# Scan phase: the delta·u product moved from Vector to GpSimd with a single buffer, and the softplus and z read-out steps regrouped on Scalar

A Trainium2 kernel in raw Bass, reviewed for correctness before it was run.

## The reference

~~~python
import numpy as np
import jax
import jax.numpy as jnp
def _softmax(x, axis=-1):
    return jax.nn.softmax(x, axis=axis)
def _gelu(x):
    return jax.nn.gelu(x, approximate=True)
def _silu(x):
    return jax.nn.silu(x)
def _sigmoid(x):
    return jax.nn.sigmoid(x)
def _layernorm(x, axis=-1, eps=1e-05):
    m = jnp.mean(x, axis=axis, keepdims=True)
    v = jnp.var(x, axis=axis, keepdims=True)
    return (x - m) / jnp.sqrt(v + eps)
def _scatter_add(tgt, idx, src, axis=0):
    return tgt.at[idx].add(src)
def _segment_sum(src, seg, n):
    return jax.ops.segment_sum(src, seg, n)
kernel_name = 'mk_cond_seq_d1_seqx_r2_ef6715'
def setup_inputs(seed: int=0):
    np.random.seed(seed)
    _w = jnp.asarray
    def _rec_inputs():
        import jax
        import jax.numpy as jnp
        _rk = jax.random.key(seed)
        x = -0.0005207 + 1.001 * jax.random.normal(jax.random.fold_in(_rk, 1), (4, 1024, 512), jnp.float32)
        _lenS = 1024 - jax.random.randint(jax.random.fold_in(_rk, 7), (4,), 0, max(1, 1024 // 4) + 1, jnp.int32)
        _lenS2 = 1024 - jax.random.randint(jax.random.fold_in(_rk, 8), (4,), 0, max(1, 1024 // 4) + 1, jnp.int32)
        cond_2048 = 0.0061147 + 1.02565 * jax.random.normal(jax.random.fold_in(_rk, 11), (4, 1024), jnp.float32)
        cond_1024 = 0.00786388 + 1.0143 * jax.random.normal(jax.random.fold_in(_rk, 12), (4, 512), jnp.float32)
        return (x, cond_2048, cond_1024)
    x, cond_2048, cond_1024 = _rec_inputs()
    def _L0_cond_setup():
        import jax, jax.numpy as jnp
        import numpy as np
        B, S, D, E, N, R = (2, 512, 512, 1024, 16, 64)
        EPS = 1e-05
        def _ln(x, g, b):
            m = jnp.mean(x, -1, keepdims=True)
            v = jnp.mean((x - m) ** 2, -1, keepdims=True)
            return (x - m) * jax.lax.rsqrt(v + EPS) * g + b
        def _ssm(u, Wdbc, Wdt, bdt, Alog, Dp):
            dbc = jnp.einsum('bse,re->bsr', u, Wdbc)
            dlt, Bm, Cm = jnp.split(dbc, [R, R + N], axis=-1)
            delta = jax.nn.softplus(jnp.einsum('bsr,er->bse', dlt, Wdt) + bdt)
            A = -jnp.exp(Alog)
            dA = jnp.exp(delta[..., None] * A)
            dBu = delta[..., None] * Bm[:, :, None, :] * u[..., None]
            def step(h, xs):
                dA_t, dBu_t, C_t = xs
                h = dA_t * h + dBu_t
                y = jnp.einsum('ben,bn->be', h, C_t)
                return (h, y)
            h0 = jnp.zeros((u.shape[0], u.shape[2], N), u.dtype)
            _, ys = jax.lax.scan(step, h0, (dA.swapaxes(0, 1), dBu.swapaxes(0, 1), Cm.swapaxes(0, 1)))
            return ys.swapaxes(0, 1) + u * Dp
        key = jax.random.key(seed)
        ks = jax.random.split(key, 16)
        f = lambda k, sh, s=0.02: jax.random.normal(k, sh, jnp.float32) * s
        Alog = jnp.log(jnp.tile(jnp.arange(1, N + 1, dtype=jnp.float32), (E, 1)))
        return dict(x=f(ks[0], (B, S, D), 1.0), c=f(ks[1], (B, 2 * D), 1.0), w=f(ks[2], (B, D), 1.0), norm1_g=jnp.ones((D,)), norm1_b=jnp.zeros((D,)), norm2_g=jnp.ones((D,)), norm2_b=jnp.zeros((D,)), Wx=f(ks[3], (E, D)), bx=jnp.zeros((E,)), Wz=f(ks[4], (E, D)), bz=jnp.zeros((E,)), Wf=f(ks[5], (D, E)), bf=jnp.zeros((D,)), Wada=f(ks[6], (3 * D, 2 * D)), bada=jnp.zeros((3 * D,)), Wc1=f(ks[7], (E, E)), bc1=jnp.zeros((E,)), Wc2=f(ks[8], (E, E)), bc2=jnp.zeros((E,)), Wdbc1=f(ks[9], (R + 2 * N, E)), Wdt1=f(ks[10], (E, R)), bdt1=jnp.zeros((E,)), Alog1=Alog, Dp1=jnp.ones((E,)), Wdbc2=f(ks[11], (R + 2 * N, E)), Wdt2=f(ks[12], (E, R)), bdt2=jnp.zeros((E,)), Alog2=Alog, Dp2=jnp.ones((E,)))
    _L0_cond_all = _L0_cond_setup()
    _L0_cond_in = {k: v for k, v in _L0_cond_all.items() if k in ('norm1_g', 'norm1_b', 'norm2_g', 'norm2_b', 'Wx', 'bx', 'Wz', 'bz', 'Wf', 'bf', 'Wada', 'bada', 'Wc1', 'bc1', 'Wc2', 'bc2', 'Wdbc1', 'Wdt1', 'bdt1', 'Alog1', 'Dp1', 'Wdbc2', 'Wdt2', 'bdt2', 'Alog2', 'Dp2')}
    del _L0_cond_all
    return {'x': x, 'cond_2048': cond_2048, 'cond_1024': cond_1024, 'L0_cond_norm1_g': _L0_cond_in['norm1_g'], 'L0_cond_norm1_b': _L0_cond_in['norm1_b'], 'L0_cond_norm2_g': _L0_cond_in['norm2_g'], 'L0_cond_norm2_b': _L0_cond_in['norm2_b'], 'L0_cond_Wx': _L0_cond_in['Wx'], 'L0_cond_bx': _L0_cond_in['bx'], 'L0_cond_Wz': _L0_cond_in['Wz'], 'L0_cond_bz': _L0_cond_in['bz'], 'L0_cond_Wf': _L0_cond_in['Wf'], 'L0_cond_bf': _L0_cond_in['bf'], 'L0_cond_Wada': _L0_cond_in['Wada'], 'L0_cond_bada': _L0_cond_in['bada'], 'L0_cond_Wc1': _L0_cond_in['Wc1'], 'L0_cond_bc1': _L0_cond_in['bc1'], 'L0_cond_Wc2': _L0_cond_in['Wc2'], 'L0_cond_bc2': _L0_cond_in['bc2'], 'L0_cond_Wdbc1': _L0_cond_in['Wdbc1'], 'L0_cond_Wdt1': _L0_cond_in['Wdt1'], 'L0_cond_bdt1': _L0_cond_in['bdt1'], 'L0_cond_Alog1': _L0_cond_in['Alog1'], 'L0_cond_Dp1': _L0_cond_in['Dp1'], 'L0_cond_Wdbc2': _L0_cond_in['Wdbc2'], 'L0_cond_Wdt2': _L0_cond_in['Wdt2'], 'L0_cond_bdt2': _L0_cond_in['bdt2'], 'L0_cond_Alog2': _L0_cond_in['Alog2'], 'L0_cond_Dp2': _L0_cond_in['Dp2']}
def reference(x, cond_2048, cond_1024, L0_cond_norm1_g, L0_cond_norm1_b, L0_cond_norm2_g, L0_cond_norm2_b, L0_cond_Wx, L0_cond_bx, L0_cond_Wz, L0_cond_bz, L0_cond_Wf, L0_cond_bf, L0_cond_Wada, L0_cond_bada, L0_cond_Wc1, L0_cond_bc1, L0_cond_Wc2, L0_cond_bc2, L0_cond_Wdbc1, L0_cond_Wdt1, L0_cond_bdt1, L0_cond_Alog1, L0_cond_Dp1, L0_cond_Wdbc2, L0_cond_Wdt2, L0_cond_bdt2, L0_cond_Alog2, L0_cond_Dp2):
    import jax
    import jax.numpy as jnp
    def _L0_cond_ref(x, c, w, norm1_g, norm1_b, norm2_g, norm2_b, Wx, bx, Wz, bz, Wf, bf, Wada, bada, Wc1, bc1, Wc2, bc2, Wdbc1, Wdt1, bdt1, Alog1, Dp1, Wdbc2, Wdt2, bdt2, Alog2, Dp2):
        import jax, jax.numpy as jnp
        import numpy as np
        B, S, D, E, N, R = (2, 512, 512, 1024, 16, 64)
        EPS = 1e-05
        def _ln(x, g, b):
            m = jnp.mean(x, -1, keepdims=True)
            v = jnp.mean((x - m) ** 2, -1, keepdims=True)
            return (x - m) * jax.lax.rsqrt(v + EPS) * g + b
        def _ssm(u, Wdbc, Wdt, bdt, Alog, Dp):
            dbc = jnp.einsum('bse,re->bsr', u, Wdbc)
            dlt, Bm, Cm = jnp.split(dbc, [R, R + N], axis=-1)
            delta = jax.nn.softplus(jnp.einsum('bsr,er->bse', dlt, Wdt) + bdt)
            A = -jnp.exp(Alog)
            dA = jnp.exp(delta[..., None] * A)
            dBu = delta[..., None] * Bm[:, :, None, :] * u[..., None]
            def step(h, xs):
                dA_t, dBu_t, C_t = xs
                h = dA_t * h + dBu_t
                y = jnp.einsum('ben,bn->be', h, C_t)
                return (h, y)
            h0 = jnp.zeros((u.shape[0], u.shape[2], N), u.dtype)
            _, ys = jax.lax.scan(step, h0, (dA.swapaxes(0, 1), dBu.swapaxes(0, 1), Cm.swapaxes(0, 1)))
            return ys.swapaxes(0, 1) + u * Dp
        ada = jax.nn.silu(c) @ Wada.T + bada
        shift, scale, gate = jnp.split(ada, 3, axis=1)
        x_ssm = _ln(x, norm1_g, norm1_b)
        x_ssm = x_ssm * (1.0 + scale[:, None, :]) + shift[:, None, :]
        skip = x_ssm
        x_ssm = _ln(x_ssm, norm2_g, norm2_b)
        mz = jnp.einsum('bsd,ed->bse', x_ssm, Wz) + bz
        mx = jnp.einsum('bsd,ed->bse', x_ssm, Wx) + bx
        act_mx = jax.nn.silu(mx)
        z1 = jnp.einsum('bse,fe->bsf', mz, Wc1) + bc1
        z1 = _ssm(z1, Wdbc1, Wdt1, bdt1, Alog1, Dp1)
        y1 = act_mx * z1
        z2 = jnp.einsum('bse,fe->bsf', mz, Wc2) + bc2
        z2 = jnp.flip(z2, axis=1)
        z2 = _ssm(z2, Wdbc2, Wdt2, bdt2, Alog2, Dp2)
        z2 = jnp.flip(z2, axis=1)
        y2 = act_mx * z2
        out = jnp.einsum('bse,de->bsd', y1 + y2, Wf) + bf + skip
        return x + gate[:, None, :] * out
    x = _L0_cond_ref(x, cond_2048, cond_1024, L0_cond_norm1_g, L0_cond_norm1_b, L0_cond_norm2_g, L0_cond_norm2_b, L0_cond_Wx, L0_cond_bx, L0_cond_Wz, L0_cond_bz, L0_cond_Wf, L0_cond_bf, L0_cond_Wada, L0_cond_bada, L0_cond_Wc1, L0_cond_bc1, L0_cond_Wc2, L0_cond_bc2, L0_cond_Wdbc1, L0_cond_Wdt1, L0_cond_bdt1, L0_cond_Alog1, L0_cond_Dp1, L0_cond_Wdbc2, L0_cond_Wdt2, L0_cond_bdt2, L0_cond_Alog2, L0_cond_Dp2)
    return x
_drawn_inputs = setup_inputs
def setup_inputs(seed=0):
    import zlib
    import numpy as np
    out = dict(_drawn_inputs(seed))
    spreads = {'L0_cond_norm1_g': (1.0, 0.2),
     'L0_cond_norm1_b': (0.0, 0.1),
     'L0_cond_norm2_g': (1.0, 0.2),
     'L0_cond_norm2_b': (0.0, 0.1),
     'L0_cond_bx': (0.0, 0.1),
     'L0_cond_bz': (0.0, 0.1),
     'L0_cond_bf': (0.0, 0.1),
     'L0_cond_bada': (0.0, 0.1),
     'L0_cond_bc1': (0.0, 0.1),
     'L0_cond_bc2': (0.0, 0.1),
     'L0_cond_bdt1': (0.0, 0.1),
     'L0_cond_Dp1': (1.0, 0.2),
     'L0_cond_bdt2': (0.0, 0.1),
     'L0_cond_Dp2': (1.0, 0.2)}
    factors = {}
    for name, (base, spread) in spreads.items():
        noise = np.random.default_rng([zlib.crc32(name.encode()), seed]).standard_normal(out[name].shape)
        drawn = base * np.exp(spread * noise) if base else spread * noise
        out[name] = jnp.asarray(drawn.astype(out[name].dtype))
    for name, factor in factors.items():
        out[name] = (out[name] * factor).astype(out[name].dtype)
    return out
~~~

## The kernel before

This version passed the check below.

Parts that the change does not touch are left out, as marked.

~~~python
import concourse.bass as bass
from concourse import mybir
from contextlib import ExitStack
fp32 = mybir.dt.float32
ALU = mybir.AluOpType
ACT = mybir.ActivationFunctionType
B, S, D, E, N, R = 4, 1024, 512, 1024, 16, 64
P = 128
TC = 512
NC = B * S // TC
DT = D // P
ET = E // P
KE = E // P
TB = TC // P
NG = 4
GR = N // NG
RD = R + 2 * N
SEGS = 4
HALF = [0, 1, 1, 0]
UPB = SEGS * ET
LOW = -40.0
EPS = 1e-5
PA, PBZ, PBD, PDP, PBX, NP_ = 0, N, N + 1, N + 2, N + 3, N + 4
# ... lines 24 to 45 left out
def setup_kernel(nc, t, scratch):
    with ExitStack() as ctx:
        def sb(name, shape):
            return ctx.enter_context(nc.sbuf_tensor(name, shape, fp32))
        def sem(name):
            return ctx.enter_context(nc.semaphore(name))
# ... lines 52 to 66 left out
        bfb = sb("bfb", [P, D])
        par = sb("par", [P, 2, ET, NP_])
        rows = sb("rows", [B, 6, D])
        ct = sb("ct", [P, KE * B])
# ... lines 71 to 81 left out
        ps = [ctx.enter_context(nc.psum_tensor(f"ps{i}", [P, TC], fp32)) for i in range(8)]
# ... lines 83 to 101 left out
        NF = 2 * ET
        @block.sync
        def _(sp):
# ... lines 105 to 109 left out
            sp.dma_start(wdbc[:], t["wdbcT"]).then_inc(fold_in, 16)
            sp.dma_start(par[:], t["par"]).then_inc(fold_in, 16)
            for n, name in enumerate(("g2", "b2", "bgate")):
                sp.dma_start(cols[:, n, :], t[name]).then_inc(cols_in, 16)
# ... lines 114 to 134 left out
            sp.wait_ge(bcz_ready, NF)
            sp.dma_start(scratch["par"].rearrange("f p n -> p f n"),
                         par[:].rearrange("p a e n -> p (a e) n")).then_inc(par_out, 16)
            for c in range(NC):
                for r in ([c, NC] if c == NC - 2 else [c]):
# ... lines 140 to 148 left out
            for j in range(2):
                sp.wait_ge(wcz_out[j], 16 * NF // 2)
                sp.wait_ge(xnt_out[j], 16 * (NC // 2 + (1 if j == 0 else 0)))
                sp.wait_ge(dbo_out[j], 32 * (NC + 1))
        @block.gpsimd
        def _(pool):
            nc.gpsimd.memset(mhalf[:], -0.5)
            nc.gpsimd.memset(ident[:], 0.0).then_inc(id_ready, 1)
            pool.wait_ge(id_ready, 1)
            nc.gpsimd.affine_select(out=ident[:], in_=ident[:], compare_op=ALU.not_equal, fill=1.0, base=0,
                                    pattern=[[-1, P]], channel_multiplier=1).then_inc(id_ready, 1)
            for k in range(2):
                pool.dma_start(xin[:, k], t["x"][k]).then_inc(x_in[k], 16)
            pool.wait_ge(gs_in, 16)
            pool.wait_ge(cols_in, 64)
            with pool.Fori(0, NC // 2) as b:
                for k in range(2):
                    c = 2 * b + k
                    for half in range(2):
                        pool.wait_ge(ve_ready, 2 * c + half + 1)
                        nc.gpsimd.tensor_tensor(rs[:], ve[:], mhalf[:], ALU.pow).then_inc(rs_ready, 1)
                        if half == 0:
                            for j in range(TB):
                                pool.wait_ge(n1_ready, TB * c + j + 1)
                                nc.gpsimd.tensor_tensor(xin[:, k, j, :], xin[:, k, j, :], shift[:],
                                                        ALU.add).then_inc(x1_ready, 1)
                    pool.wait_ge(x1_ready, TB * c + TB)
                    pool.wait_ge(xsk_out, 16 * c)
                    for j in range(TB):
                        last = nc.gpsimd.tensor_tensor(xsk[:, j, :], xin[:, k, j, :], bfb[:], ALU.add)
                    last.then_inc(xsk_ready, 1)
                    pool.wait_ge(xsk_ready, c + 1)
                    pool.dma_start(scratch["xs"][c], xsk[:]).then_inc(xsk_out, 16)
                    pool.wait_ge(n2_ready, TB * (c + 1))
                    pool.dma_start(xin[:, k], t["x"][c + 2]).then_inc(x_in[k], 16)
            for k in range(2):
                pool.wait_ge(x_in[k], 16 * (NC // 2 + 1))
            pool.wait_ge(xsk_out, 16 * NC)
        @block.scalar
        def _(act):
# ... lines 189 to 192 left out
            act.wait_ge(cc_step, 2)
            nc.scalar.activation(cc[:], cc[:], ACT.Ln, bias=1.0).then_inc(cc_step, 1)
            act.wait_ge(cc_step, 3)
            nc.scalar.activation(cc[:], cc[:], ACT.Exp, scale=-1.0).then_inc(cc_step, 1)
            act.wait_ge(fold_in, 64)
            nc.scalar.activation(par[:, :, :, PA:PA + N].rearrange("p a e n -> p (a e) n"),
                                 par[:, :, :, PA:PA + N].rearrange("p a e n -> p (a e) n"),
                                 ACT.Exp).then_inc(par_ready, 1)
            for f in range(NF + 1):
                if f < NF:
# ... lines 203 to 206 left out
                    act.wait_ge(bias_mm, f + 1)
                    bcz = par[:, f // ET, f % ET, PBZ:PBZ + 1]
                    nc.scalar.activation(bcz, ps[4][:, f:f + 1], ACT.Identity, bias=bcz).then_inc(bcz_ready, 1)
                if f >= 1:
                    act.wait_ge(wczt_mm, f)
# ... lines 212 to 215 left out
            for c in range(NC):
# ... lines 217 to 219 left out
                for d in range(DT):
                    act.wait_ge(xnt_mm, DT * c + d + 1)
                    nc.scalar.activation(xnt[:, c % 2, d, :], ps[d][:], ACT.Identity, scale=cols[:, 0, d:d + 1],
                                         bias=cols[:, 1, d:d + 1]).then_inc(xnt_ready, 1)
        @block.vector
        def _(dve):
            dve.wait_ge(c_in, 16)
            nc.vector.tensor_scalar(cc[:], ct[:], LOW, None, ALU.max).then_inc(cc_step, 1)
            dve.wait_ge(cc_step, 4)
            nc.vector.tensor_tensor(ct[:], ct[:], cc[:], ALU.mult).then_inc(silu_ready, 1)
            dve.wait_ge(par_ready, 1)
            nc.vector.tensor_scalar(par[:, :, :, PA:PA + N].rearrange("p a e n -> p (a e) n"),
                                    par[:, :, :, PA:PA + N].rearrange("p a e n -> p (a e) n"),
                                    -1.0, None, ALU.mult).then_inc(par_ready, 1)
            dve.wait_ge(ada_mm, 3)
            dve.wait_ge(rows_in, 64)
# ... lines 236 to 238 left out
            dve.wait_ge(row_step, 2)
            nc.vector.tensor_tensor(rows[:, 4, :], rows[:, 0, :], rows[:, 3, :], ALU.mult)
            nc.vector.tensor_tensor(rows[:, 1, :], rows[:, 1, :], rows[:, 3, :], ALU.mult).then_inc(row_step, 1)
            dve.wait_ge(row_step, 3)
            nc.vector.tensor_tensor(rows[:, 5, :], rows[:, 1, :], rows[:, 2, :], ALU.add).then_inc(row_step, 1)
# ... lines 244 to 248 left out
            def normalise(c, b, k):
                for half in range(2):
# ... lines 251 to 263 left out
                    for j in range(TB):
                        if half == 0:
                            nc.vector.tensor_scalar(xin[:, k, j, :], xin[:, k, j, :], mv[:, j, 0:1], rs[:, j:j + 1],
                                                    ALU.subtract, ALU.mult).then_inc(n0_ready, 1)
                        else:
                            nc.vector.tensor_scalar(xn2[:, bass.ds(TB * c + j, 1), :], xin[:, k, j, :], mv[:, j, 0:1],
                                                    rs[:, j:j + 1], ALU.subtract, ALU.mult).then_inc(n2_ready, 1)
                    if half == 0:
                        for j in range(TB):
                            dve.wait_ge(n0_ready, TB * c + j + 1)
                            nc.vector.tensor_tensor(xin[:, k, j, :], xin[:, k, j, :], gs[:, bass.ds(b, 1), 0, :],
                                                    ALU.mult).then_inc(n1_ready, 1)
            with dve.Fori(0, NC // 2) as b:
                nc.vector.tensor_copy(shift[:], gs[:, bass.ds(b, 1), 1, :])
# ... lines 278 to 292 left out
        def _(pe):
# ... lines 294 to 308 left out
            def transposed(f):
# ... lines 310 to 320 left out
                pe.wait_ge(bcz_ready, f + 1)
                last = nc.tensor.matmul(ps[7][0:RD, 32 + d:33 + d], wdbc[:, d, e, :], par[:, d, e, PBZ:PBZ + 1],
                                        start=(e == 0), stop=(e == ET - 1), skip_group_check=True)
                last.then_inc(wczt_mm, 1)
# ... lines 325 to 349 left out
                                                ident[:], start=True, stop=True, is_transpose=True)
                    last.then_inc(xnt_mm, 1)
                pe.wait_ge(xnt_ready, DT * (c + 1))
                pe.wait_ge(proj_ready, 2)
                for d in range(2):
                    if c >= 1:
                        pe.wait_ge(dbo_ready, 2 * (c - 1) + d + 1)
                    for k in range(DT):
                        last = nc.tensor.matmul(ps[4 + d][0:RD, :], wproj[:, d, k, :], xnt[:, c % 2, k, :],
                                                start=(k == 0), stop=(k == DT - 1))
                    last.then_inc(dbc_mm, 1)
def ssm_kernel(nc, t, scratch):
    with ExitStack() as ctx:
        def sb(name, shape):
            return ctx.enter_context(nc.sbuf_tensor(name, shape, fp32))
        def sem(name):
            return ctx.enter_context(nc.semaphore(name))
        gate, ident = t["gate"], t["ident"]
        bcb = sb("bcb", [P, 2, GR, NG, TC])
        decay = sb("decay", [P, 2, NG, TC])
        state = sb("state", [P, GR, NG, TC])
        xn = sb("xn", [P, 2, DT, TC])
        dl = sb("dl", [R, 2, TC])
        wzs = sb("wzs", [P, 2, D])
        wdt = sb("wdt", [R, 2, P])
        wtail = sb("wtail", [P, 2, D])
        par = sb("upar", [P, 2, NP_])
        u, delta, du, ud = (sb(n, [P, 2, TC]) for n in ("u", "delta", "du", "ud"))
        soft = sb("soft", [P, TC])
        mx, sig = (sb(n, [P, TC]) for n in ("mx", "sig"))
        ym = sb("ym", [P, 2, 2, TC])
        ygate = sb("ygate", [P, 2, TC])
        xskip = sb("xskip", [P, TB, D])
        res = sb("res", [P, DT, TC])
        carry = sb("carry", [P, ET * N])
        first_state = sb("first_state", [P, 2, N])
        yps = [ctx.enter_context(nc.psum_tensor(f"yps{j}", [P, TC], fp32)) for j in range(2)]
        zps = ctx.enter_context(nc.psum_tensor("zps", [P, TC], fp32))
        dps = ctx.enter_context(nc.psum_tensor("dps", [P, TC], fp32))
        ops = [ctx.enter_context(nc.psum_tensor(f"ops{d}", [P, TC], fp32)) for d in range(DT)]
        unit_in, tail_in, xn_in, ym_in, ym_out = ([sem(f"{n}{j}") for j in range(2)] for n in (
            "unit_in", "tail_in", "xn_in", "ym_in", "ym_out"))
        b_in = [sem(f"b_in{g}") for g in range(GR)]
        c_in = [sem(f"c_in{g}") for g in range(GR)]
        xskip_in, res_in, res_out = sem("xskip_in"), sem("res_in"), sem("res_out")
        z_mm, d_mm, group_done, tr_mm, tail_mm, init_mm = (sem(n) for n in (
            "z_mm", "d_mm", "group_done", "tr_mm", "tail_mm", "init_mm"))
        u_ready, d_read, soft_step, soft_ready, ud_ready, decay_ready, mx_ready, sig_step, sig_ready = (
            sem(n) for n in ("u_ready", "d_read", "soft_step", "soft_ready", "ud_ready", "decay_ready",
                             "mx_ready", "sig_step", "sig_ready"))
        delta_ready, du_ready, scanned, prod_ready, y_read, clamp_ready, act_ready, y_ready, res_ready = (
            sem(n) for n in ("delta_ready", "du_ready", "scanned", "prod_ready", "y_read",
                             "clamp_ready", "act_ready", "y_ready", "res_ready"))
        carried, saved, dbu_ready = sem("carried"), sem("saved"), sem("dbu_ready")
        block = ctx.enter_context(nc.Block())
        def done(count):
            return value(count + 1)
        class Unit:
            def __init__(self, b, db, s, i, n, final=False):
# ... lines 409 to 423 left out
                self.has_next_segment = not (final and s == SEGS - 1)
                self.has_next = self.has_next_segment or not self.last
                self.next_tile = count(0, 0, 0) if self.last else tile + 1
                self.next_s = (s + 1) % SEGS if self.last else s
# ... lines 428 to 451 left out
        def _(sp):
# ... lines 453 to 460 left out
            def load_parameters(j, tile):
                sp.dma_start(par[:, j, :], scratch["par"][tile]).then_inc(unit_in[j], 16)
            def load_tokens(chunk, s):
                sp.dma_start(xn[:, s % 2], scratch["xn"][chunk]).then_inc(xn_in[s % 2], 16)
                sp.dma_start(dl[:, s % 2, :], scratch["dl"][s // 2, chunk]).then_inc(xn_in[s % 2], 16)
            def load_row_group(which, chunk, s, g):
                rows = scratch["bc"][s // 2, chunk, N * which + NG * g:N * which + NG * (g + 1), :]
                sp.dma_start(bcb[:, which, g].rearrange("p n t -> p (n t)"),
                             rows.rearrange("n t -> (n t)").partition_broadcast(P)
# ... lines 470 to 476 left out
            def reload_rows(which, g, q, chunk, s):
                sp.wait_ge((dbu_ready, prod_ready)[which], value(GR * q + g + 1))
                load_row_group(which, chunk, s, g)
            def unit(x):
# ... lines 481 to 483 left out
                if x.has_prev:
                    before, prev_tile = row(x.prev_b * 2 + HALF[x.prev_s]), row(x.prev_tile)
                    mx_done, tails, stored = row(x.f + 1), row(x.q), row(x.f + 1)
                if x.has_next:
                    sp.wait_ge(decay_ready, done(GR * x.q))
                    load_weights(1 - x.j, next_row)
                    if x.prev_forward:
# ... lines 491 to 495 left out
                if x.first:
# ... lines 497 to 499 left out
                    if x.has_next_segment:
                        sp.wait_ge(z_mm, value(x.q + 2))
                        load_tokens(nxt, (x.s + 1) % SEGS)
                    if x.backward:
                        sp.wait_ge(init_mm, done(x.w))
                        sp.dma_start(xskip[:], scratch["xs"][chunk]).then_inc(xskip_in, 16)
                if x.last and x.has_next_segment:
                    for which, g in ((0, 0), (0, 1), (0, 2), (0, 3), (1, 0), (1, 1)):
                        reload_rows(which, g, x.q, nxt, (x.s + 1) % SEGS)
                if x.prev_forward:
                    sp.wait_ge(act_ready, stored)
                    sp.dma_start(scratch["ym"][HALF[x.prev_s], prev_tile],
                                 ym[:, 1 - x.j]).then_inc(ym_out[1 - x.j], 16)
                if x.backward:
# ... lines 514 to 517 left out
                    else:
                        sp.wait_ge(y_ready, done(x.v - 1))
                    sp.dma_start(ym[:, x.j], scratch["ym"][HALF[x.s], tile]).then_inc(ym_in[x.j], 16)
                if x.first and x.prev_backward:
# ... lines 522 to 525 left out
            def store_result(chunk, segments):
                sp.wait_ge(res_ready, done(DT * segments))
                sp.dma_start(t["out"][chunk], res[:]).then_inc(res_out, 16)
            x = units(sp, unit)
# ... lines 530 to 534 left out
        def _(pe):
# ... lines 536 to 538 left out
            def delta_product(j, s, q, qs, b_seg):
                pe.wait_ge(unit_in[j], value(48 * (qs + 1)))
                pe.wait_ge(xn_in[s % 2], value(32 * (b_seg + 1)))
                pe.wait_ge(d_read, done(q))
                nc.tensor.matmul(dps[:], wdt[:, j, :], dl[:, s % 2, :], start=True, stop=True).then_inc(d_mm, 1)
            def z_product(j, s):
                for k in range(DT):
                    last = nc.tensor.matmul(zps[:], wzs[:, j, k * P:(k + 1) * P], xn[:, s % 2, k, :],
                                            start=(k == 0), stop=(k == DT - 1))
                last.then_inc(z_mm, 1)
            def transpose_y(j, q):
                pe.wait_ge(y_read, value(q + 3))
                for k in range(TB):
                    last = nc.tensor.matmul(zps[:, k * P:(k + 1) * P], ym[:, j, 0, k * P:(k + 1) * P], ident[:],
                                            start=True, stop=True, is_transpose=True)
                last.then_inc(tr_mm, 1)
            def project(j, v, qs, stop):
                pe.wait_ge(tail_in[j], value(16 * (qs + 1)))
                pe.wait_ge(y_ready, done(v + 1))
                for d in range(DT):
                    last = nc.tensor.matmul(ops[d][:], wtail[:, j, d * P:(d + 1) * P], ygate[:, j, :],
                                            start=False, stop=stop, skip_group_check=True)
                last.then_inc(tail_mm, 1)
            def transpose_group(j, q, g):
                pe.wait_ge(prod_ready, value(GR * q + g + 1))
                for n in range(NG):
                    for k in range(TB):
                        last = nc.tensor.matmul(yps[j][:, k * P:(k + 1) * P], state[:, g, n, k * P:(k + 1) * P],
                                                ident[:], start=False, stop=(g == GR - 1 and n == NG - 1),
                                                is_transpose=True, skip_group_check=True)
                last.then_inc(group_done, 1)
            def unit(x):
                if x.has_next:
                    pairs = x.b * 2 + (x.s // 2) if not x.last else x.b * 2 + ((x.s + 1) // 2)
                    delta_product(1 - x.j, x.next_s, x.q + 1, x.next_qs, pairs)
                if x.has_prev:
                    transpose_group(1 - x.j, x.q - 1, GR - 1)
                if x.has_next:
                    pe.wait_ge(u_ready, done(x.q + 1))
                    if x.prev_forward:
                        pe.wait_ge(mx_ready, done(x.f))
                    if x.prev_backward:
                        pe.wait_ge(y_ready, done(x.v - 1))
                    z_product(1 - x.j, x.next_s)
                for g in range(GR):
                    if g == 0:
                        pe.wait_ge(ud_ready, value(x.q + 1))
                        pe.wait_ge(y_read, value(x.q + 1))
                        for k in range(TB):
                            nc.tensor.matmul(yps[x.j][:, k * P:(k + 1) * P], ud[:, x.j, k * P:(k + 1) * P], ident[:],
                                             start=(k == 0), stop=False, is_transpose=True, skip_group_check=True)
                    if g < GR - 1 or not x.has_next:
                        transpose_group(x.j, x.q, g)
                    if g == 0 and x.has_next and (x.prev_backward or not x.backward):
                        pe.wait_ge(u_ready, done(x.q + 2))
                    if g == 0 and x.prev_backward:
                        transpose_y(1 - x.j, x.q - 1)
                        project(1 - x.j, x.v - 1, x.prev_qs, x.first)
                    if g == 0 and not x.backward:
                        pe.wait_ge(tail_in[x.j], value(16 * (x.qs + 1)))
                        for k in range(DT):
                            last = nc.tensor.matmul(zps[:], wtail[:, x.j, k * P:(k + 1) * P], xn[:, x.s % 2, k, :],
                                                    start=(k == 0), stop=(k == DT - 1))
                        last.then_inc(tail_mm, 1)
                if x.first and x.backward:
                    pe.wait_ge(res_ready, done(DT * x.w))
                    pe.wait_ge(xskip_in, value(16 * (x.w + 1)))
                    for d in range(DT):
                        for k in range(TB):
                            last = nc.tensor.matmul(ops[d][:, k * P:(k + 1) * P], xskip[:, k, d * P:(d + 1) * P],
                                                    ident[:], start=(k == 0), stop=False, is_transpose=True,
                                                    skip_group_check=True)
                    last.then_inc(init_mm, 1)
            delta_product(0, 0, 0, 0, 0)
            z_product(0, 0)
            x = units(pe, unit)
            transpose_y(x.j, x.q)
            project(x.j, x.v, x.qs, True)
        @block.scalar
        def _(act):
            nc.scalar.preload_act_table_set("natural_log_exp_and_others")
            for s in (d_read, u_ready, decay_ready, mx_ready):
                act.sem_inc(s, 1)
            def start_delta(j, q, qs):
                act.wait_ge(unit_in[j], value(48 * (qs + 1)))
                act.wait_ge(d_mm, value(q + 1))
                nc.scalar.activation(soft[:], dps[:], ACT.Abs, bias=par[:, j, PBD:PBD + 1]).then_inc(soft_step, 1)
                nc.scalar.activation(delta[:, j, :], dps[:], ACT.Relu, bias=par[:, j, PBD:PBD + 1]).then_inc(d_read, 1)
            def finish_soft(j, q):
                act.wait_ge(soft_step, value(2 * q + 1))
                nc.scalar.activation(soft[:], soft[:], ACT.Exp, scale=-1.0).then_inc(soft_step, 1)
                act.wait_ge(z_mm, value(q + 1))
                nc.scalar.activation(u[:, j, :], zps[:], ACT.Identity, bias=par[:, j, PBZ:PBZ + 1]).then_inc(u_ready, 1)
                act.wait_ge(soft_step, value(2 * q + 2))
                nc.scalar.activation(soft[:], soft[:], ACT.Ln, bias=1.0).then_inc(soft_ready, 1)
                act.wait_ge(u_ready, done(q + 1))
                if q != 0:
                    act.wait_ge(group_done, value(GR * q))
                nc.scalar.activation(ud[:, j, :], u[:, j, :], ACT.Copy, scale=par[:, j, PDP:PDP + 1]).then_inc(ud_ready, 1)
            def unit(x):
                for g in range(GR):
                    if g == 0:
                        act.wait_ge(delta_ready, value(x.q + 1))
                    act.wait_ge(scanned, value(GR * x.q + g + 1))
                    for n in range(NG):
                        m = NG * g + n
                        last = nc.scalar.activation(decay[:, g % 2, n, :], delta[:, x.j, :], ACT.Exp,
                                                    scale=par[:, x.j, PA + m:PA + m + 1])
                    last.then_inc(decay_ready, 1)
                    if g == 1 and x.has_next:
                        act.wait_ge(decay_ready, done(GR * x.q))
                        start_delta(1 - x.j, x.q + 1, x.next_qs)
                    if g == 2 and x.has_next:
                        finish_soft(1 - x.j, x.q + 1)
                    if g == 2 and x.prev_forward:
                        if x.prev_s == 0:
                            act.wait_ge(y_ready, done(2 * ET * x.b))
                        act.wait_ge(ym_out[1 - x.j], value(16 * (x.prev_qs - x.b * ET + 1)))
                        act.wait_ge(group_done, value(GR * (x.q + 1)))
                        act.wait_ge(y_read, value(x.q + 1))
                        nc.scalar.activation(ym[:, 1 - x.j, 0, :], yps[1 - x.j][:], ACT.Copy).then_inc(y_read, 1)
                        act.wait_ge(clamp_ready, value(x.f))
                        nc.scalar.activation(sig[:], sig[:], ACT.Exp, scale=-1.0).then_inc(sig_step, 1)
                        act.wait_ge(sig_step, value(2 * x.f - 1))
                        nc.scalar.activation(sig[:], sig[:], ACT.Ln, bias=1.0).then_inc(sig_step, 1)
                        act.wait_ge(sig_step, value(2 * x.f))
                        nc.scalar.activation(sig[:], sig[:], ACT.Exp, scale=-1.0).then_inc(sig_ready, 1)
                if not x.backward:
                    act.wait_ge(tail_mm, done(x.q + 1))
                    act.wait_ge(act_ready, done(x.f))
                    nc.scalar.activation(mx[:], zps[:], ACT.Identity, bias=par[:, x.j, PBX:PBX + 1]).then_inc(mx_ready, 1)
            start_delta(0, 0, 0)
            finish_soft(0, 0)
            units(act, unit)
        @block.gpsimd
        def _(pool):
            def unit(x):
                for g in range(GR):
                    if g == 0:
                        pool.wait_ge(du_ready, done(x.q + 1))
                    pool.wait_ge(b_in[g], value(16 * (x.b * SEGS + x.s + 1)))
                    pool.wait_ge(group_done, value(GR * x.q + g + 1))
                    nc.gpsimd.tensor_tensor(state[:, g], bcb[:, 0, g],
                                            du[:, x.j:x.j + 1, :].broadcast_to([P, NG, TC]),
                                            ALU.mult).then_inc(dbu_ready, 1)
            units(pool, unit)
        @block.vector
        def _(dve):
            dve.sem_inc(scanned, 2)
            dve.sem_inc(y_read, 2)
            for s in (du_ready, act_ready, y_ready, res_ready, carried):
                dve.sem_inc(s, 1)
            def finish_delta(j, q):
                dve.wait_ge(soft_ready, value(q + 1))
                nc.vector.tensor_tensor(delta[:, j, :], delta[:, j, :], soft[:], ALU.add).then_inc(delta_ready, 1)
            def finish_du(j, q):
                dve.wait_ge(delta_ready, value(q + 1))
                dve.wait_ge(u_ready, done(q + 1))
                nc.vector.tensor_tensor(du[:, j, :], delta[:, j, :], u[:, j, :], ALU.mult).then_inc(du_ready, 1)
            def sum_y(j, q, qs, b):
                dve.wait_ge(group_done, value(GR * (q + 2)))
                dve.wait_ge(ym_in[j], value(16 * (qs - b * ET - ET + 1)))
                dve.wait_ge(y_read, value(q + 2))
                nc.vector.tensor_tensor(ym[:, j, 0, :], yps[j][:], ym[:, j, 0, :], ALU.add).then_inc(y_read, 1)
            def gate_y(j, v, tails):
                dve.wait_ge(tr_mm, done(v + 1))
                dve.wait_ge(tail_mm, done(tails))
                nc.vector.tensor_tensor(ygate[:, j, :], zps[:], ym[:, j, 1, :], ALU.mult).then_inc(y_ready, 1)
            def results(b, w, tails):
                dve.wait_ge(tail_mm, done(tails))
                dve.wait_ge(res_in, value(16 * (w + 1)))
                for d in range(DT):
                    nc.vector.scalar_tensor_tensor(out=res[:, d, :], in0=ops[d][:], scalar=gate[:, bass.ds(value(b), 1), d],
                                                   in1=res[:, d, :], op0=ALU.mult, op1=ALU.add).then_inc(res_ready, 1)
            def unit(x):
                step = -1 if x.backward else 1
                second = x.s % 2 == 1
                firsts = x.direction * ET + x.tile
                def scan(g, n):
                    m = NG * g + n
                    h = state[:, g, n, ::step]
                    return nc.vector.tensor_tensor_scan(h, decay[:, g % 2, n, ::step], h,
                                                        first_state[:, x.j, m:m + 1] if second else 0.0,
                                                        ALU.mult, ALU.add)
                def save_carry(g):
                    edge = 0 if x.backward else TC - 1
                    dve.wait_ge(scanned, value(GR * x.q + g + 3))
                    if x.first and g == 0:
                        dve.wait_ge(carried, done(ET * x.direction))
                    nc.vector.tensor_copy(carry[:, bass.ds(value(x.tile * N + NG * g), NG)],
                                          state[:, g, :, edge]).then_inc(saved, 1)
                def product(g):
                    dve.wait_ge(c_in[g], value(16 * (x.b * SEGS + x.s + 1)))
                    dve.wait_ge(scanned, value(GR * x.q + g + 3))
                    if not second:
                        dve.wait_ge(saved, value(firsts * GR + g + 1))
                    nc.vector.tensor_tensor(state[:, g], state[:, g], bcb[:, 1, g], ALU.mult).then_inc(prod_ready, 1)
                if second:
                    dve.wait_ge(carried, done(firsts + 1))
                for g in range(GR):
                    dve.wait_ge(decay_ready, done(GR * x.q + g + 1))
                    dve.wait_ge(dbu_ready, value(GR * x.q + g + 1))
                    scan(g, 0)
                    if g > 0 and not second:
                        save_carry(g - 1)
                    for n in range(1, NG):
                        last = scan(g, n)
                    last.then_inc(scanned, 1)
                    if g == 0 and x.prev_forward:
                        dve.wait_ge(mx_ready, done(x.f))
                        dve.wait_ge(act_ready, done(x.f - 1))
                        nc.vector.tensor_scalar(sig[:], mx[:], LOW, None, ALU.max).then_inc(clamp_ready, 1)
                    if g == 1 and x.prev_backward:
                        sum_y(1 - x.j, x.q - 1, x.prev_qs, x.prev_b)
                    if g == 2 and x.has_next:
                        finish_delta(1 - x.j, x.q + 1)
                    if g == 2 and x.prev_backward:
                        gate_y(1 - x.j, x.v - 1, x.q - 2)
                    if g == 2 and x.has_next:
                        finish_du(1 - x.j, x.q + 1)
                    if g == 3 and x.prev_forward:
                        if x.prev_s == 0:
                            dve.wait_ge(y_ready, done(2 * ET * x.b))
                        dve.wait_ge(ym_out[1 - x.j], value(16 * (x.prev_qs - x.b * ET + 1)))
                        dve.wait_ge(sig_ready, value(x.f))
                        nc.vector.tensor_tensor(ym[:, 1 - x.j, 1, :], mx[:], sig[:], ALU.mult).then_inc(act_ready, 1)
                    if g > 0:
                        product(g - 1)
                if x.has_next and x.next_s % 2 == 1:
                    later = x.b * 2 + x.next_s // 2
                    dve.wait_ge(saved, value((later * ET + x.next_tile + 1) * GR))
                    dve.wait_ge(scanned, value(GR * x.q + 2))
                    nc.vector.tensor_copy(first_state[:, 1 - x.j, :],
                                          carry[:, bass.ds(value(x.next_tile * N), N)]).then_inc(carried, 1)
                if not second:
                    save_carry(GR - 1)
                product(GR - 1)
                if x.first and x.prev_backward:
                    results(x.prev_b, x.w - 1, x.q)
            finish_delta(0, 0)
            finish_du(0, 0)
            x = units(dve, unit)
            sum_y(x.j, x.q, x.qs, x.b)
            gate_y(x.j, x.v, x.q - 1)
            results(x.b, x.w, x.q + 1)
def build(nc, t):
    with ExitStack() as ctx:
        scratch = {
            "gs": nc.dram_tensor("gs_s", (B, 2, D), fp32).ap(),
            "wz": nc.dram_tensor("wz_s", (2 * ET, P, D), fp32).ap(),
            "par": nc.dram_tensor("par_s", (2 * ET, P, NP_), fp32).ap(),
            "xn": nc.dram_tensor("xn_s", (NC + 1, P, DT, TC), fp32).ap(),
            "dl": nc.dram_tensor("dl_s", (2, NC + 1, R, TC), fp32).ap(),
            "bc": nc.dram_tensor("bc_s", (2, NC + 1, 2 * N, TC), fp32).ap(),
            "xs": nc.dram_tensor("xs_s", (NC, P, TB, D), fp32).ap(),
            "ym": nc.dram_tensor("ym_s", (2, ET, P, 2, TC), fp32).ap(),
        }
        t["gate"] = ctx.enter_context(nc.sbuf_tensor("gate", [P, B, DT], fp32))
        t["ident"] = ctx.enter_context(nc.sbuf_tensor("ident", [P, P], fp32))
        setup_kernel(nc, t, scratch)
        ssm_kernel(nc, t, scratch)
def kernel(**inputs):
    import numpy as np
    import concourse.bacc as bacc
    from concourse.bass_utils import run_bass_kernel_spmd
    a = {k.replace("L0_cond_", ""): np.asarray(v) for k, v in inputs.items()}
    def tiles(m):
        return m.reshape(m.shape[0] // P, P, *m.shape[1:]).swapaxes(0, 1)
    x = a["x"]
    xc = x.reshape(NC, TB, P, D).transpose(0, 2, 1, 3)
    par = np.concatenate([np.concatenate([
        tiles(a[f"Alog{d}"]),
        *(tiles(a[n].reshape(E, 1)) for n in (f"bc{d}", f"bdt{d}", f"Dp{d}", "bx"))], axis=2)[:, None]
        for d in (1, 2)], axis=1)
    arrays = {
        "x": np.concatenate([xc, xc[:2]]),
        "xT": x.reshape(B, 2, TC, DT, P).transpose(0, 1, 4, 3, 2).reshape(NC, P, DT, TC),
        "cT": tiles(a["cond_2048"].T).reshape(P, KE * B),
        "wadaT": tiles(a["Wada"].T),
# ... lines 818 to 825 left out
        "wfT": a["Wf"].T.reshape(ET, P, D),
        "par": par,
    }
    nc = bacc.Bacc("TRN2", target_bir_lowering=False, num_devices=1)
    feed, t = {}, {}
    for name, v in arrays.items():
        v = np.ascontiguousarray(v)
        feed[f"in_{name}"] = v
        t[name] = nc.dram_tensor(f"in_{name}", v.shape, mybir.dt.from_np(v.dtype), kind="ExternalInput").ap()
    t["out"] = nc.dram_tensor("out_t", (NC, P, DT, TC), fp32, kind="ExternalOutput").ap()
# ... lines 836 to 839 left out
~~~

## The change

The change takes one multiply per unit off the Vector engine: GpSimd now forms `du = delta * u` itself, just before the four group products that consume it. Since only GpSimd touches `du`, it shrinks to one `[P, TC]` buffer. On Scalar the whole softplus chain runs in `start_delta`, so Vector can finish `delta` one group earlier. The z read-out becomes its own step, `read_z`, with a wait that protects `u` from GpSimd's later read.

~~~diff
--- before.py
+++ after.py
@@ -373,9 +373,10 @@
         wzs = sb("wzs", [P, 2, D])
         wdt = sb("wdt", [R, 2, P])
         wtail = sb("wtail", [P, 2, D])
         par = sb("upar", [P, 2, NP_])
-        u, delta, du, ud = (sb(n, [P, 2, TC]) for n in ("u", "delta", "du", "ud"))
+        u, delta, ud = (sb(n, [P, 2, TC]) for n in ("u", "delta", "ud"))
+        du = sb("du", [P, TC])
         soft = sb("soft", [P, TC])
         mx, sig = (sb(n, [P, TC]) for n in ("mx", "sig"))
         ym = sb("ym", [P, 2, 2, TC])
         ygate = sb("ygate", [P, 2, TC])
@@ -623,15 +624,17 @@
                 act.wait_ge(unit_in[j], value(48 * (qs + 1)))
                 act.wait_ge(d_mm, value(q + 1))
                 nc.scalar.activation(soft[:], dps[:], ACT.Abs, bias=par[:, j, PBD:PBD + 1]).then_inc(soft_step, 1)
                 nc.scalar.activation(delta[:, j, :], dps[:], ACT.Relu, bias=par[:, j, PBD:PBD + 1]).then_inc(d_read, 1)
-            def finish_soft(j, q):
                 act.wait_ge(soft_step, value(2 * q + 1))
                 nc.scalar.activation(soft[:], soft[:], ACT.Exp, scale=-1.0).then_inc(soft_step, 1)
-                act.wait_ge(z_mm, value(q + 1))
-                nc.scalar.activation(u[:, j, :], zps[:], ACT.Identity, bias=par[:, j, PBZ:PBZ + 1]).then_inc(u_ready, 1)
                 act.wait_ge(soft_step, value(2 * q + 2))
                 nc.scalar.activation(soft[:], soft[:], ACT.Ln, bias=1.0).then_inc(soft_ready, 1)
+            def read_z(j, q):
+                act.wait_ge(z_mm, value(q + 1))
+                if q != 0:
+                    act.wait_ge(dbu_ready, value(GR * (q - 1)))
+                nc.scalar.activation(u[:, j, :], zps[:], ACT.Identity, bias=par[:, j, PBZ:PBZ + 1]).then_inc(u_ready, 1)
                 act.wait_ge(u_ready, done(q + 1))
                 if q != 0:
                     act.wait_ge(group_done, value(GR * q))
                 nc.scalar.activation(ud[:, j, :], u[:, j, :], ACT.Copy, scale=par[:, j, PDP:PDP + 1]).then_inc(ud_ready, 1)
@@ -648,9 +651,9 @@
                     if g == 1 and x.has_next:
                         act.wait_ge(decay_ready, done(GR * x.q))
                         start_delta(1 - x.j, x.q + 1, x.next_qs)
                     if g == 2 and x.has_next:
-                        finish_soft(1 - x.j, x.q + 1)
+                        read_z(1 - x.j, x.q + 1)
                     if g == 2 and x.prev_forward:
                         if x.prev_s == 0:
                             act.wait_ge(y_ready, done(2 * ET * x.b))
                         act.wait_ge(ym_out[1 - x.j], value(16 * (x.prev_qs - x.b * ET + 1)))
@@ -667,35 +670,34 @@
                     act.wait_ge(tail_mm, done(x.q + 1))
                     act.wait_ge(act_ready, done(x.f))
                     nc.scalar.activation(mx[:], zps[:], ACT.Identity, bias=par[:, x.j, PBX:PBX + 1]).then_inc(mx_ready, 1)
             start_delta(0, 0, 0)
-            finish_soft(0, 0)
+            read_z(0, 0)
             units(act, unit)
         @block.gpsimd
         def _(pool):
             def unit(x):
                 for g in range(GR):
                     if g == 0:
-                        pool.wait_ge(du_ready, done(x.q + 1))
+                        pool.wait_ge(delta_ready, value(x.q + 1))
+                        pool.wait_ge(u_ready, done(x.q + 1))
+                        nc.gpsimd.tensor_tensor(du[:], delta[:, x.j, :], u[:, x.j, :], ALU.mult).then_inc(du_ready, 1)
+                        pool.wait_ge(du_ready, value(x.q + 1))
                     pool.wait_ge(b_in[g], value(16 * (x.b * SEGS + x.s + 1)))
                     pool.wait_ge(group_done, value(GR * x.q + g + 1))
                     nc.gpsimd.tensor_tensor(state[:, g], bcb[:, 0, g],
-                                            du[:, x.j:x.j + 1, :].broadcast_to([P, NG, TC]),
+                                            du[:].unsqueeze(1).broadcast_to([P, NG, TC]),
                                             ALU.mult).then_inc(dbu_ready, 1)
             units(pool, unit)
         @block.vector
         def _(dve):
             dve.sem_inc(scanned, 2)
             dve.sem_inc(y_read, 2)
-            for s in (du_ready, act_ready, y_ready, res_ready, carried):
+            for s in (act_ready, y_ready, res_ready, carried):
                 dve.sem_inc(s, 1)
             def finish_delta(j, q):
                 dve.wait_ge(soft_ready, value(q + 1))
                 nc.vector.tensor_tensor(delta[:, j, :], delta[:, j, :], soft[:], ALU.add).then_inc(delta_ready, 1)
-            def finish_du(j, q):
-                dve.wait_ge(delta_ready, value(q + 1))
-                dve.wait_ge(u_ready, done(q + 1))
-                nc.vector.tensor_tensor(du[:, j, :], delta[:, j, :], u[:, j, :], ALU.mult).then_inc(du_ready, 1)
             def sum_y(j, q, qs, b):
                 dve.wait_ge(group_done, value(GR * (q + 2)))
                 dve.wait_ge(ym_in[j], value(16 * (qs - b * ET - ET + 1)))
                 dve.wait_ge(y_read, value(q + 2))
@@ -749,14 +751,12 @@
                         dve.wait_ge(act_ready, done(x.f - 1))
                         nc.vector.tensor_scalar(sig[:], mx[:], LOW, None, ALU.max).then_inc(clamp_ready, 1)
                     if g == 1 and x.prev_backward:
                         sum_y(1 - x.j, x.q - 1, x.prev_qs, x.prev_b)
-                    if g == 2 and x.has_next:
+                    if g == 1 and x.has_next:
                         finish_delta(1 - x.j, x.q + 1)
                     if g == 2 and x.prev_backward:
                         gate_y(1 - x.j, x.v - 1, x.q - 2)
-                    if g == 2 and x.has_next:
-                        finish_du(1 - x.j, x.q + 1)
                     if g == 3 and x.prev_forward:
                         if x.prev_s == 0:
                             dve.wait_ge(y_ready, done(2 * ET * x.b))
                         dve.wait_ge(ym_out[1 - x.j], value(16 * (x.prev_qs - x.b * ET + 1)))
@@ -775,9 +775,8 @@
                 product(GR - 1)
                 if x.first and x.prev_backward:
                     results(x.prev_b, x.w - 1, x.q)
             finish_delta(0, 0)
-            finish_du(0, 0)
             x = units(dve, unit)
             sum_y(x.j, x.q, x.qs, x.b)
             gate_y(x.j, x.v, x.q - 1)
             results(x.b, x.w, x.q + 1)
~~~

## The check

The check is the build for the chip, then a run in the instruction-level simulator with its race detector on. The run must end, and the outputs must be finite and agree with the reference within bounds. The ways it can end:

A. it passes
B. a data race: two accesses to the same memory (SBUF, PSUM or DRAM) that nothing orders, a PSUM bank conflict among them
C. a semaphore race: a wait that different increments can meet, or an increment or clear that is not ordered with a wait and can change what the wait sees
D. deadlock or hang: instructions wait on each other for ever, whether the build finds the cycle, the simulator stops, or the run times out
E. NaN or inf turns up in an output or on the way
F. wrong values: finite, but they differ from the reference by more than the check allows
G. a read of memory that was never written or still holds another tile's data, or an access out of bounds
H. the build refuses the kernel: no space, an operand or instruction that the hardware rules do not allow, or a check of the builder such as low-precision accumulation
I. the chip stops the program with an error

## The review, before the run

The unit index is q, the slot is j, and there are four groups per unit. `scanned` starts at 2 and `u_ready` at 1. The GpSimd waits on `group_done`, at `GR * x.q + g + 1`, fit a start of 4.

**`du`, the new single buffer.** GpSimd writes it at g == 0 and reads it in all four `state[:, g]` products.
- Read after write is closed by `pool.wait_ge(du_ready, value(x.q + 1))`. The initial `sem_inc` of `du_ready` is gone, and the threshold changed from `done` to `value`, so the counts agree.
- Write after read is the doubtful part. Before unit q+1 overwrites `du`, GpSimd waits only on `delta_ready >= q+2` and `u_ready >= q+3`.
- That `delta_ready` increment comes from Vector's `finish_delta` in unit q, now at g == 1. Vector has then seen only `dbu_ready >= 4q+2`.
- That `u_ready` increment comes from `read_z(q+1)`. It waits for `dbu_ready >= 4q`, and Scalar has seen 4q+1 real scans.
- Neither wait covers the products of groups 2 and 3 of unit q, which still read `du`. No `pool.wait_ge(dbu_ready, value(GR * x.q))` stands before the write, so only GpSimd issue order separates the accesses.

For an elementwise operation each core handles its own partitions in order, so the values should be right on silicon. The detector may still demand completion. The old code guards such same-engine cases. `product` waits on `saved` before Vector overwrites `state` that Vector's own `save_carry` read, and no other wait implies that one. Scalar likewise waits on its own `decay_ready` before rewriting `delta`. The old two-slot `du` was written by Vector and ordered through `dbu_ready`.

**`u`.** Unit q rewrites the slot that GpSimd read in unit q-2. `act.wait_ge(dbu_ready, value(GR * (q - 1)))` covers every product through q-2, and so that read. Scalar's own earlier `ud` read is covered through PE's `ud_ready` wait and the later `z_mm`. Safe.

**`delta`.** `start_delta(q+1)` runs after 4q real scans. These imply all products of unit q-1, hence its GpSimd `du` read and its decays. `finish_delta` waits for `soft_ready`, which follows Relu on Scalar. Safe.

**`soft`.** It gets two `soft_step` increments per unit, against waits of 2q+1 and 2q+2. The next Abs follows Scalar's `delta_ready >= q+1` wait at g == 0, after Vector's read of `soft`. Safe.

**`zps` and `dps`.** PE still waits `u_ready` at `done(q+2)` before reusing `zps`, and `d_read` before `dps`. Safe.

**Deadlock.** Vector at g == 1 now waits for `soft_ready(q+1)`.
- Scalar supplies it at its own g == 1, needing 4q real scans, the weights and `d_mm(q+1)`.
- PE issues that `delta_product` at the start of unit q, before it waits for any product of unit q. `z_product` also precedes group 0.
- GpSimd needs `u_ready` and `delta_ready` for its unit; both are produced during the previous unit. No cycle was found.

**Zero threshold.** The new `dbu_ready` wait is 0 on the first use of `read_z` in a unit. Setup already has a register wait at zero, `pool.wait_ge(xsk_out, 16 * c)`. Not alarming.

**Semaphore increments.** `du_ready` and `dbu_ready` are incremented only by GpSimd, so no foreign increment can satisfy their waits.

**Shapes and space.** `du[:].unsqueeze(1).broadcast_to([P, NG, TC])` yields the old operand shape, and SBUF use falls. The small build risk is the `unsqueeze` method.

**Numerics.** The product is the same fp32 multiply, and the softplus formula and its operation order are unchanged.

The place that deserves the least trust is the rewrite of `du` against the group 2 and 3 products of the previous unit.

A 0.33, B 0.56, C 0.02, D 0.03, E 0.01, F 0.02, G 0.01, H 0.02, I 0.00

Forecast: B

## The result

The version failed with a data race.

~~~text
RaceCondition: Single-core race (core 0)
WRITE(du) without proper synchronization with prior op READ(du) which is Pool instruction #115, but this WRITE is only synchronized with Pool instructions through #113.
Prior Instruction I-8941 :  PL TensorTensor wait:S[group_done]>=4 out=[dt.float32@state_set+6144:[[8192, 128], [1, 2048]]] in=[dt.float32@bcb_set+6144:[[16384, 128], [1, 2048]], dt.float32@du_set:[[512, 128], [0, 4], [1, 512]]] op=AluOpType.mult  update:S[dbu_ready]++1
Current Instruction I-8966 :  PL TensorTensor wait:S[u_ready]>=R[Pool_tmp_8963] out=[dt.float32@du_set:[[512, 128], [1, 512]]] in=[dt.float32@delta_set+512:[[1024, 128], [1, 512]], dt.float32@u_set+512:[[1024, 128], [1, 512]]] op=AluOpType.mult  update:S[du_ready]++1
~~~

## The repair

A later version passed the same check. Against the failing version:

~~~diff
--- before.py
+++ after.py
@@ -368,20 +368,19 @@
         bcb = sb("bcb", [P, 2, GR, NG, TC])
         decay = sb("decay", [P, 2, NG, TC])
         state = sb("state", [P, GR, NG, TC])
         xn = sb("xn", [P, 2, DT, TC])
         dl = sb("dl", [R, 2, TC])
         wzs = sb("wzs", [P, 2, D])
         wdt = sb("wdt", [R, 2, P])
         wtail = sb("wtail", [P, 2, D])
         par = sb("upar", [P, 2, NP_])
-        u, delta, ud = (sb(n, [P, 2, TC]) for n in ("u", "delta", "ud"))
-        du = sb("du", [P, TC])
+        u, delta, du, ud = (sb(n, [P, 2, TC]) for n in ("u", "delta", "du", "ud"))
         soft = sb("soft", [P, TC])
         mx, sig = (sb(n, [P, TC]) for n in ("mx", "sig"))
         ym = sb("ym", [P, 2, 2, TC])
         ygate = sb("ygate", [P, 2, TC])
         xskip = sb("xskip", [P, TB, D])
         res = sb("res", [P, DT, TC])
         carry = sb("carry", [P, ET * N])
         first_state = sb("first_state", [P, 2, N])
         yps = [ctx.enter_context(nc.psum_tensor(f"yps{j}", [P, TC], fp32)) for j in range(2)]
@@ -625,20 +624,18 @@
                 act.wait_ge(d_mm, value(q + 1))
                 nc.scalar.activation(soft[:], dps[:], ACT.Abs, bias=par[:, j, PBD:PBD + 1]).then_inc(soft_step, 1)
                 nc.scalar.activation(delta[:, j, :], dps[:], ACT.Relu, bias=par[:, j, PBD:PBD + 1]).then_inc(d_read, 1)
                 act.wait_ge(soft_step, value(2 * q + 1))
                 nc.scalar.activation(soft[:], soft[:], ACT.Exp, scale=-1.0).then_inc(soft_step, 1)
                 act.wait_ge(soft_step, value(2 * q + 2))
                 nc.scalar.activation(soft[:], soft[:], ACT.Ln, bias=1.0).then_inc(soft_ready, 1)
             def read_z(j, q):
                 act.wait_ge(z_mm, value(q + 1))
-                if q != 0:
-                    act.wait_ge(dbu_ready, value(GR * (q - 1)))
                 nc.scalar.activation(u[:, j, :], zps[:], ACT.Identity, bias=par[:, j, PBZ:PBZ + 1]).then_inc(u_ready, 1)
                 act.wait_ge(u_ready, done(q + 1))
                 if q != 0:
                     act.wait_ge(group_done, value(GR * q))
                 nc.scalar.activation(ud[:, j, :], u[:, j, :], ACT.Copy, scale=par[:, j, PDP:PDP + 1]).then_inc(ud_ready, 1)
             def unit(x):
                 for g in range(GR):
                     if g == 0:
                         act.wait_ge(delta_ready, value(x.q + 1))
@@ -674,24 +671,24 @@
             read_z(0, 0)
             units(act, unit)
         @block.gpsimd
         def _(pool):
             def unit(x):
                 for g in range(GR):
                     if g == 0:
                         pool.wait_ge(delta_ready, value(x.q + 1))
                         pool.wait_ge(u_ready, done(x.q + 1))
-                        nc.gpsimd.tensor_tensor(du[:], delta[:, x.j, :], u[:, x.j, :], ALU.mult).then_inc(du_ready, 1)
+                        nc.gpsimd.tensor_tensor(du[:, x.j, :], delta[:, x.j, :], u[:, x.j, :], ALU.mult).then_inc(du_ready, 1)
                         pool.wait_ge(du_ready, value(x.q + 1))
                     pool.wait_ge(b_in[g], value(16 * (x.b * SEGS + x.s + 1)))
                     pool.wait_ge(group_done, value(GR * x.q + g + 1))
                     nc.gpsimd.tensor_tensor(state[:, g], bcb[:, 0, g],
-                                            du[:].unsqueeze(1).broadcast_to([P, NG, TC]),
+                                            du[:, x.j:x.j + 1, :].broadcast_to([P, NG, TC]),
                                             ALU.mult).then_inc(dbu_ready, 1)
             units(pool, unit)
         @block.vector
         def _(dve):
             dve.sem_inc(scanned, 2)
             dve.sem_inc(y_read, 2)
             for s in (act_ready, y_ready, res_ready, carried):
                 dve.sem_inc(s, 1)
             def finish_delta(j, q):
~~~

## Which parts matter

Each of these was run through the same check:

- the repair without its part at lines 634 to 635 (from `if q != 0:`) of the failing version: passed the check
- only the part of the repair at lines 377 to 378 (from `u, delta, ud = (sb(n, [P, 2, TC]) for n in ("u", "delta", "ud"))`) of the failing version: was refused by the build ("AssertionError: tensor_tensor free size mismatch: AP[0] has 1024 elements per partition, AP[1] has 512 elements per partition /   line 675, in ssm_kernel: @block.gpsimd /   line 689, in _: units(pool, unit)")
- only the part of the repair at lines 683 to 683 (from `nc.gpsimd.tensor_tensor(du[:], delta[:, x.j, :], u[:, x.j, :], ALU.mul`) of the failing version: was refused by the build ("IndexError: too many indices for AP: access pattern is 2-dimensional, but 3 were indexed /   line 676, in ssm_kernel: @block.gpsimd /   line 690, in _: units(pool, unit)")
- only the part of the repair at lines 688 to 688 (from `du[:].unsqueeze(1).broadcast_to([P, NG, TC]),`) of the failing version: was refused by the build ("IndexError: too many indices for AP: access pattern is 2-dimensional, but 3 were indexed /   line 676, in ssm_kernel: @block.gpsimd /   line 690, in _: units(pool, unit)")
- the repair without its part at lines 377 to 378 (from `u, delta, ud = (sb(n, [P, 2, TC]) for n in ("u", "delta", "ud"))`) of the failing version: was refused by the build ("IndexError: too many indices for AP: access pattern is 2-dimensional, but 3 were indexed /   line 674, in ssm_kernel: @block.gpsimd /   line 688, in _: units(pool, unit)")
- the repair without its part at lines 683 to 683 (from `nc.gpsimd.tensor_tensor(du[:], delta[:, x.j, :], u[:, x.j, :], ALU.mul`) of the failing version: was refused by the build ("AssertionError: tensor_tensor free size mismatch: AP[0] has 1024 elements per partition, AP[1] has 512 elements per partition /   line 673, in ssm_kernel: @block.gpsimd /   line 687, in _: units(pool, unit)")

## Why

**The fault.** The change shrinks the buffer to `du = sb("du", [P, TC])` and lets GpSimd write it with `nc.gpsimd.tensor_tensor(du[:], delta[:, x.j, :], u[:, x.j, :], ALU.mult)`. All four group products of a unit read it. The next unit's write then hits the same bytes, and no semaphore orders it after the last two of those reads.

**Matching the message.** The prior instruction writes `state_set+6144`. One group holds NG * TC = 2048 elements, so this is group 3. It waits for `group_done>=4`, and GR * q + g + 1 = 4 with g = 3 gives q = 0. The current instruction reads `delta_set+512` and `u_set+512`, which is slot 1. That fits the du product of the following unit; its threshold sits in a register, so the message does not print the number.

**What the write waits for.**
- `delta_ready`: Vector raises it in `finish_delta`, now called at `if g == 1 and x.has_next`. In unit 0, Vector has by then passed `dve.wait_ge(dbu_ready, value(GR * x.q + g + 1))` with threshold 2. That covers products 0 and 1.
- `u_ready`: Scalar raises it in `read_z` at its g == 2, after `scanned` reached 3. `scanned` starts at 2, so one real scan is known, and it covers product 0. The new wait in `read_z` adds `dbu_ready` >= GR * (1 - 1) = 0.

The best cover is product 1, and products 2 and 3 are left open. If consecutive products carry consecutive Pool numbers, product 3 is #115 and product 1 is #113, as printed. GpSimd's own wait on `du_ready` orders the write before that unit's reads; it does not cover those reads, which are issued after it. Leaving `finish_delta` at g == 2 would have covered product 2 but still not product 3 (not run).

**The repair.** `du` becomes `[P, 2, TC]` again. The write goes to `du[:, x.j, :]` and the products read `du[:, x.j:x.j + 1, :]`. Unit q+1 now overwrites what unit q-1 read. Those reads are the products up to `dbu_ready` = 4q. The existing `delta_ready` wait already implies `dbu_ready` >= 4q + 2, so the order is carried by semaphores. This cures the hazard and does not merely silence the check.

**Which parts matter.** The repair also deletes the `dbu_ready` wait in `read_z`. With that deletion left out the repair still passed, so it has nothing to do with the race. That the full repair passes also shows the wait was not needed for `u`. `read_z` for unit q+1 follows 4q+1 real scans, which imply more than `dbu_ready` >= 4q.

The declaration, the write and the broadcast operand form one shape change. Every partial run of those three that is shown was refused by the build over a size or index mismatch. Those runs show only that the three belong together and say nothing about the race.

**Not settled.** A single buffer with `pool.wait_ge(dbu_ready, value(GR * x.q))` before the write should also give the order, at no cost in space (not run). What Pool numbering counts is inferred from the match above.

## On a chip

Probably only the checker objects: the Trainium skill's GPSIMD Engine Reference says each core serves its own sixteen partitions and starts the next instruction once its share of the last is done. Here the core that read a partition of `du` is the one that rewrites it. No chip run is shown.

## The review in hindsight

The review named the cause and the letter. The deciding step was turning each wait in front of the `du` write into a count of finished products: "Vector has then seen only `dbu_ready >= 4q+2`" and "Neither wait covers the products of groups 2 and 3 of unit q". For q = 0 this is the gap between #115 and #113.

It left 0.33 on a pass because issue order on one engine might have been enough. It had listed code against that reading, such as the `saved` wait before `product`.

The `u` paragraph reaches a right verdict and rests it on `act.wait_ge(dbu_ready, value(GR * (q - 1)))`, which does cover the read. It does not notice that this wait is redundant. The review's own count under `du`, that Scalar has seen 4q+1 real scans, already implies it, and the repaired version passes without the line.

## What to carry to other kernels

When a buffer's writer moves to the engine that reads it and the buffer shrinks to one slot, look for a wait that orders each write after the last read of the previous round. Issue order on that engine did not satisfy this race detector. Translate every wait before the write into how many of the earlier reads it proves finished, and compare that with all of them. Here a second slot moved the reads to be covered one unit further back, within what the existing waits already proved finished; redo the count for any new number of slots.
